# Ordering the two producers of the first split attention tiles (ScalarE/Pool for tile 0, VectorE for the rest) at the start of the output projection

A Trainium2 kernel in raw Bass, reviewed for correctness before it was run.

## The reference

~~~python
import numpy as np
import jax
import jax.numpy as jnp
def _softmax(x, axis=-1):
    return jax.nn.softmax(x, axis=axis)
def _gelu(x):
    return jax.nn.gelu(x, approximate=True)
def _silu(x):
    return jax.nn.silu(x)
def _sigmoid(x):
    return jax.nn.sigmoid(x)
def _layernorm(x, axis=-1, eps=1e-05):
    m = jnp.mean(x, axis=axis, keepdims=True)
    v = jnp.var(x, axis=axis, keepdims=True)
    return (x - m) / jnp.sqrt(v + eps)
def _scatter_add(tgt, idx, src, axis=0):
    return tgt.at[idx].add(src)
def _segment_sum(src, seg, n):
    return jax.ops.segment_sum(src, seg, n)
kernel_name = 'mk_xattn_seq_d1_seqx_r4_1aaac0'
def setup_inputs(seed: int=0):
    np.random.seed(seed)
    _w = jnp.asarray
    def _rec_inputs():
        import jax
        import jax.numpy as jnp
        _rk = jax.random.key(seed)
        x = -0.000125 + 0.9999 * jax.random.normal(jax.random.fold_in(_rk, 1), (2, 512, 1024), jnp.float32)
        _lenS = 512 - jax.random.randint(jax.random.fold_in(_rk, 7), (2,), 0, max(1, 512 // 4) + 1, jnp.int32)
        _lenS2 = 1024 - jax.random.randint(jax.random.fold_in(_rk, 8), (2,), 0, max(1, 1024 // 4) + 1, jnp.int32)
        _ctx_4096P = jax.random.normal(jax.random.fold_in(_rk, 11), (2, 16, 1024), jnp.float32)
        _ctx_4096c = jax.random.dirichlet(jax.random.fold_in(_rk, 511), 0.3 * jnp.ones((16,), jnp.float32), (2, 1024))
        _ctx_4096t = jnp.einsum('bsk,bkd->bsd', _ctx_4096c, _ctx_4096P)
        _ctx_4096t = _ctx_4096t * jax.lax.rsqrt(jnp.mean(jnp.square(_ctx_4096t)) + 1e-12) * 0.953939
        ctx_4096 = 0.000227908 + 0.99994 * (_ctx_4096t + 0.3 * jax.random.normal(jax.random.fold_in(_rk, 611), (2, 1024, 1024), jnp.float32))
        _validS = jnp.arange(512)[None, :] < _lenS[:, None]
        _validS2 = jnp.arange(1024)[None, :] < _lenS2[:, None]
        _causal = jnp.tril(jnp.ones((512, 512), dtype=bool))
        mask_BxS2_bf1 = jnp.ones((2, 1024), dtype=bool)
        return (x, ctx_4096, mask_BxS2_bf1)
    x, ctx_4096, mask_BxS2_bf1 = _rec_inputs()
    def _L0_xattn_setup():
        import jax, jax.numpy as jnp
        import numpy as np
        HIDDEN = 1024
        HEADS = 32
        HEAD_DIM = HIDDEN // HEADS
        LN_EPS = 1e-05
        def _split_heads(x):
            B, S, _ = x.shape
            return x.reshape(B, S, HEADS, HEAD_DIM).transpose(0, 2, 1, 3)
        key = jax.random.key(seed)
        ks = jax.random.split(key, 7)
        B, S, SLOTS = (2, 1024, 128)
        hidden_states = jax.random.normal(ks[0], (B, S, HIDDEN), dtype=jnp.float32)
        memory_keys = jax.random.normal(ks[1], (B, SLOTS, HIDDEN), dtype=jnp.float32)
        memory_values = jax.random.normal(ks[2], (B, SLOTS, HIDDEN), dtype=jnp.float32)
        attention_mask = jnp.ones((B, SLOTS), dtype=jnp.bool_)
        Wq = jax.random.normal(ks[3], (HIDDEN, HIDDEN), dtype=jnp.float32) / np.sqrt(HIDDEN)
        Wout = jax.random.normal(ks[4], (HIDDEN, HIDDEN), dtype=jnp.float32) / np.sqrt(HIDDEN)
        ln_gamma = jnp.ones((HIDDEN,), dtype=jnp.float32)
        ln_beta = jnp.zeros((HIDDEN,), dtype=jnp.float32)
        return dict(hidden_states=hidden_states, memory_keys=memory_keys, memory_values=memory_values, attention_mask=attention_mask, Wq=Wq, Wout=Wout, ln_gamma=ln_gamma, ln_beta=ln_beta)
    _L0_xattn_all = _L0_xattn_setup()
    _L0_xattn_in = {k: v for k, v in _L0_xattn_all.items() if k in ('Wq', 'Wout', 'ln_gamma', 'ln_beta')}
    del _L0_xattn_all
    return {'x': x, 'ctx_4096': ctx_4096, 'mask_BxS2_bf1': mask_BxS2_bf1, 'L0_xattn_Wq': _L0_xattn_in['Wq'], 'L0_xattn_Wout': _L0_xattn_in['Wout'], 'L0_xattn_ln_gamma': _L0_xattn_in['ln_gamma'], 'L0_xattn_ln_beta': _L0_xattn_in['ln_beta']}
def reference(x, ctx_4096, mask_BxS2_bf1, L0_xattn_Wq, L0_xattn_Wout, L0_xattn_ln_gamma, L0_xattn_ln_beta):
    import jax
    import jax.numpy as jnp
    def _L0_xattn_ref(hidden_states, memory_keys, memory_values, attention_mask, Wq, Wout, ln_gamma, ln_beta):
        import jax, jax.numpy as jnp
        import numpy as np
        HIDDEN = 1024
        HEADS = 32
        HEAD_DIM = HIDDEN // HEADS
        LN_EPS = 1e-05
        def _split_heads(x):
            B, S, _ = x.shape
            return x.reshape(B, S, HEADS, HEAD_DIM).transpose(0, 2, 1, 3)
        residual = hidden_states
        mu = jnp.mean(hidden_states, axis=-1, keepdims=True)
        var = jnp.var(hidden_states, axis=-1, keepdims=True)
        x = (hidden_states - mu) * jax.lax.rsqrt(var + LN_EPS) * ln_gamma + ln_beta
        Q = _split_heads(x @ Wq.T)
        K = _split_heads(memory_keys)
        V = _split_heads(memory_values)
        scale = HEAD_DIM ** (-0.5)
        scores = jnp.einsum('bhsd,bhtd->bhst', Q, K) * scale
        mask = attention_mask[:, None, None, :]
        scores = jnp.where(mask, scores, -jnp.inf)
        probs = jax.nn.softmax(scores, axis=-1)
        attn = jnp.einsum('bhst,bhtd->bhsd', probs, V)
        B, _, S, _ = attn.shape
        attn = attn.transpose(0, 2, 1, 3).reshape(B, S, HIDDEN)
        out = attn @ Wout.T
        return residual + out
    x = _L0_xattn_ref(x, ctx_4096, ctx_4096, mask_BxS2_bf1, L0_xattn_Wq, L0_xattn_Wout, L0_xattn_ln_gamma, L0_xattn_ln_beta)
    return x
_drawn_inputs = setup_inputs
def setup_inputs(seed=0):
    import zlib
    import numpy as np
    out = dict(_drawn_inputs(seed))
    spreads = {'L0_xattn_ln_gamma': (1.0, 0.2), 'L0_xattn_ln_beta': (0.0, 0.364)}
    factors = {}
    for name, (base, spread) in spreads.items():
        noise = np.random.default_rng([zlib.crc32(name.encode()), seed]).standard_normal(out[name].shape)
        drawn = base * np.exp(spread * noise) if base else spread * noise
        out[name] = jnp.asarray(drawn.astype(out[name].dtype))
    for name, factor in factors.items():
        out[name] = (out[name] * factor).astype(out[name].dtype)
    return out
~~~

## The kernel before

This version failed with a semaphore race:

~~~text
SemaphoreRace: DVE (I-2775) increments semaphore 170:al_done from 1 to 2 and is not ordered after PE (I-5520)'s wait for it >= 1, which can be met by Pool (I-724) (incremented it to 1) and also by this update: on hardware the wait may pass after either.
~~~

Parts that the change does not touch are left out, as marked.

~~~python
import numpy as np
import concourse.bass as bass
from concourse import mybir
F32 = mybir.dt.float32
F32R = mybir.dt.float32r
BF16 = mybir.dt.bfloat16
U8 = mybir.dt.uint8
ALU = mybir.AluOpType
ACT = mybir.ActivationFunctionType
BATCH, S, HID = 2, 512, 1024
T = 1024
HD = 32
P = 128
HPG = P // HD
GROUPS = HID // P
STEPS = GROUPS * BATCH
TOK = BATCH * S
TOK_TILES = TOK // P
KCH = HID // P
TT = T // P
ST = S // P
RING = 4
MASK = 3 * HD
BIAS = MASK + 1
ROWS = BIAS + 2
SCALE = float(HD) ** -0.5
W_IN = [1, 0] + [g % 2 for g in range(2, GROUPS)]
EPS = 1e-5
BIG = 1.75 * 2.0 ** 127
POOL_TILES = (0, 1, 2, 4, 5, 6)
ADDS = len(POOL_TILES) - 1
SUM_SLOT = 1
FIRST_DIRECT = min(set(range(TT)) - set(POOL_TILES))
DVE_T = 32
STACKED = 2 * HPG * 16
M_ITEMS = HPG * ST
WOUT_BLOCKS = HID // P
SUMS_AT = (2, 5, 7)
LAST_SUMS_AT = (2, 3, 4)
PROJECTED = [0, 2, 3, 1] + list(range(4, STEPS))
# ... lines 41 to 48 left out
FIRST_STEP = [
# ... lines 50 to 58 left out
STEP = [
# ... lines 60 to 86 left out
WITH_GROUP = [with_group(0, 0, 0), with_group(1, 0, 2), with_group(2, 2, 4), with_group(3, 6, 3), with_group(4, 9, 3),
              with_group(5, 12, 3), with_group(6, 15, 1), [("bias", 0), ("keys", 1)]]
ORDER = [("wq", 0), ("keys", 0)] + [i for items in WITH_GROUP for i in items]
BUFFER = {item: at % 2 for at, item in enumerate(ORDER)}
FIRST_PARITY = len(ORDER) % 2
BEFORE = 3 + M_ITEMS
BEFORE_1 = BEFORE + vector_items(FIRST_STEP)
PER_STEP = vector_items(STEP)
STEP_PARITY = (FIRST_PARITY + len(flat(FIRST_STEP))) % 2
def vector_freed(n):
    return BEFORE_1 + PER_STEP * (n - 1)
VECTOR_FREED_LAST = vector_freed(STEPS - 2) + vector_items(items_of(STEPS - 2))
VECTOR_FREED_ALL = VECTOR_FREED_LAST + vector_items(items_of(STEPS - 1))
LAST_PARITY = (STEP_PARITY + len(flat(items_of(STEPS - 2)))) % 2
def build(nc, x, ctx, mask, wq, wout, gamma, beta, out):
    def sb(name, shape, dt):
        return nc.alloc_sbuf_tensor(name, shape, dt)
    ident = sb("ident", [P, P], F32)
    ones = sb("ones", [P, HD], F32)
    QA = sb("QA", [P, STEPS, S], F32)
    R = sb("R", [P, RING * HPG * (T + S)], F32R)
    KSZ, QSZ = HPG * T, HPG * S
    q_at = {2: RING * KSZ, 3: RING * KSZ + QSZ, 1: RING * KSZ + 2 * QSZ, 0: RING * KSZ + 3 * QSZ}
    KS = [R[:, r * KSZ:(r + 1) * KSZ].rearrange("p (h t) -> p h t", h=HPG) for r in range(RING)]
    QS = [R[:, q_at[r]:q_at[r] + QSZ].rearrange("p (h s) -> p h s", h=HPG) for r in range(RING)]
# ... lines 112 to 119 left out
    AH = [at.rearrange("p (g n) -> p g n", g=GROUPS) for at in (R[:, q_at[2]:q_at[2] + HID], KTh[:, :])]
    AL = [at.rearrange("p (g n) -> p g n", g=GROUPS) for at in (R[:, q_at[2] + HID:q_at[2] + 2 * HID], KTl[:, :])]
    C = [sb(f"C{r}", [P, TT, P], F32) for r in range(RING)]
    WR = [C[i][:, :, :].rearrange("p a c -> p (a c)") for i in range(2)]
    YT = [C[3][:, 4 * i:4 * i + 4, :].rearrange("p a c -> p (a c)") for i in range(2)]
    PR = sb("PR", [P, RING, HPG, S], F32)
    XS = PR[:, :, :, :].rearrange("p a b c -> p (a b c)").rearrange("p (t c) -> p t c", t=TOK_TILES)
    acc = sb("acc", [P, HPG, S], F32)
    WS = [acc[:, 2 * g:2 * g + 2, :].rearrange("p a b -> p (a b)") for g in range(2)]
    QT = sb("QT", [P, 2, S], F32R)
# ... lines 130 to 139 left out
    SPARE = 100
# ... lines 141 to 149 left out
    GAM, BET = 0, 32
    MX = [nc.alloc_psum_tensor(f"MX{i}", [P, T], F32) for i in range(2)]
    SX = [nc.alloc_psum_tensor(f"SX{i}", [P, S], F32) for i in range(2)]
    PV = nc.alloc_psum_tensor("PV", [P, S], F32)
    SM = nc.alloc_psum_tensor("SM", [P, S], F32)
    QP = [PV, SM]
# ... lines 156 to 179 left out
    xr_in = [sem(f"xr_in{q}") for q in range(2)]
    ah_done, al_done, o_ready, o_added = sem("ah_done"), sem("al_done"), sem("o_ready"), sem("o_added")
    out_in = [sem(f"out_in{q}") for q in range(2)]
    ctx_v = ctx.rearrange("b (t p) (g c) -> p b t g c", p=P, c=P)
# ... lines 184 to 188 left out
    FIRST_ROWS, LATER_ROWS = 16 * 5, 16 * 3
    LOOPS = STEPS // RING - 1
    APART = range(LOOPS * RING + 1, STEPS)
    with nc.Block() as block:
# ... lines 193 to 316 left out
        def _(pool):
# ... lines 318 to 343 left out
            def step(n, last=False):
                for k in range(ADDS):
# ... lines 346 to 348 left out
                    if last and k == ADDS - 3:
                        pool.wait_ge(ah_done, 1)
                        nc.gpsimd.tensor_tensor(AL[0][:, :, :], QAt[:, :, 0:P], AH[0][:, :, :].bitcast(F32),
                                                ALU.subtract).then_inc(al_done, 1)
                if not is_first(n) and not last:
                    normalise(n - 1)
# ... lines 355 to 421 left out
                    wt_high(2)
                q_copy(n, PROJECTED[n])
            act.wait_ge(rows_in[0], FIRST_ROWS)
            for g in range(2, GROUPS):
                if g + 1 < GROUPS:
                    act.wait_ge(q_done, BATCH * g)
                    wt_high(g + 1)
                else:
                    bias_high(0, BUFFER["bias", 0])
                    act.wait_ge(q_done, BATCH * g)
                    nc.scalar.activation(warm[:, :], cols[:, 0:1], ACT.Exp)
                    key_high(1, BUFFER["keys", 1])
                for b in range(BATCH):
                    q_copy(BATCH * g + b, BATCH * g + b)
            def exps(n, u, tt, pair):
                for h in (2 * pair, 2 * pair + 1):
                    q = TT * HPG * n + HPG * tt + h
                    if h == 0:
                        act.wait_ge(tile_used, TT * n + tt + 1)
                        old, m = (tt - RING, n) if tt >= RING else (tt + RING, n - 1)
                        if old in POOL_TILES:
                            act.wait_ge(pool_used, ADDS * m + ADDS + max(POOL_TILES.index(old), 1))
                    act.wait_ge(scores_ready, q + 1)
                    nc.scalar.activation(PR[:, tt % RING, h, :], SX[h % 2][:, :], ACT.Exp, scale=SCALE).then_inc(exp_done, 1)
            act.sem_inc(exp_done, 2)
            def pv_copy(n):
                act.wait_ge(pv_done, n + 1)
                nc.scalar.activation(QA[:, bass.ds(n, 1), :].rearrange("p a s -> p (a s)"), PV[:, :], ACT.Copy).then_inc(pv_copied, 1)
            def high_and_bias(n, items, at):
                for kind, a, i in items:
                    if kind == "keys":
                        key_high(n + a, at % 2)
                    if kind == "bias":
                        bias_high(n + a, at % 2)
                    at += 1
                return at
            def first_attn_high():
                act.wait_ge(attn_done, STEPS)
                nc.scalar.activation(AH[0][:, :, :], QAt[:, :, 0:P], ACT.Copy).then_inc(ah_done, 1)
            def step(n, u, items, at, first=False):
                for tt in range(TT):
                    exps(n, u, tt, 0)
                    if tt == 0 and not first:
                        pv_copy(n - 1)
                    at = high_and_bias(n, items[tt][0], at)
                    exps(n, u, tt, 1)
                    at = high_and_bias(n, items[tt][1], at)
                    if isinstance(n, int) and n == STEPS - 1 and tt == TT // 2:
                        first_attn_high()
            step(0, 0, FIRST_STEP, FIRST_PARITY, first=True)
            with act.Fori(0, LOOPS) as j:
                for u in range(1, RING + 1):
                    step(RING * j + u, u, STEP, STEP_PARITY)
            for n in APART:
                step(n, n % RING, items_of(n), STEP_PARITY)
            pv_copy(STEPS - 1)
        @block.vector
        def _(dve):
            links = [0]
            def link(ins):
                links[0] += 1
                ins.then_inc(chain, 1)
                dve.wait_ge(chain, links[0])
            def statistics(b):
                ts = slice(b * ST, (b + 1) * ST)
                for t in range(b * ST, (b + 1) * ST):
                    dve.wait_ge(x_in[t], 16)
                    for half in range(2):
                        ins = nc.vector.bn_stats(stats[:, t, half, :], XS[:, t, half * S:(half + 1) * S])
                link(ins)
                for t in range(b * ST, (b + 1) * ST):
                    ins = nc.vector.bn_aggr(mv[:, t, :], stats[:, t, :, :].rearrange("p a b -> p (a b)"))
                link(ins)
                nc.vector.tensor_scalar(veps[:, ts], mv[:, ts, 1], EPS, None, ALU.add).then_inc(var_ready, 1)
            def norm_factors(b):
                ts = slice(b * ST, (b + 1) * ST)
                dve.wait_ge(sd_ready, b + 1)
                link(nc.vector.reciprocal(rstd[:, ts], sd[:, ts]))
                link(nc.vector.tensor_tensor(newt[:, ts], rstd[:, ts], rstd[:, ts], ALU.mult))
                link(nc.vector.tensor_tensor(newt[:, ts], newt[:, ts], veps[:, ts], ALU.mult))
                link(nc.vector.tensor_scalar(newt[:, ts], newt[:, ts], -0.5, 1.5, ALU.mult, ALU.add))
                link(nc.vector.tensor_tensor(rstd[:, ts], rstd[:, ts], newt[:, ts], ALU.mult))
                nc.vector.scalar_tensor_tensor(nmr[:, ts], mv[:, ts, 0], -1.0, rstd[:, ts], ALU.mult, ALU.mult).then_inc(norm_ready, 1)
            def split_x(i):
                b, k = divmod(i, KCH)
                dve.wait_ge(y_ready, i + 1)
                link(nc.vector.tensor_copy(XTh[b][:, k, :], YT[i % 2]))
                nc.vector.tensor_tensor(XTl[b][:, k, :], YT[i % 2], XTh[b][:, k, :].bitcast(F32), ALU.subtract).then_inc(xt_split, 1)
            def key_low(n, par):
                dve.wait_ge(kt_hi, n + 1)
                nc.vector.tensor_tensor(KTl[:, :], MX[par][:, :], KTh[:, :].bitcast(F32), ALU.subtract).then_inc(kt_lo, 1)
                dve.wait_ge(kt_lo, n + 1)
                dve.sem_inc(mx_freed, 1)
            def w_low(g):
                dve.wait_ge(wt_hi, g + 1)
                nc.vector.tensor_tensor(WTl[W_IN[g]], MX[BUFFER["wq", g]][:, :], WTh[W_IN[g]].bitcast(F32), ALU.subtract).then_inc(wt_lo, 1)
            statistics(0)
            norm_factors(0)
            dve.wait_ge(mask_in, 16)
            nc.vector.tensor_scalar(maskadd, maskrow, BIG, -BIG, ALU.mult, ALU.add).then_inc(mask_ready, 1)
            dve.wait_ge(aux_t, 1)
            nc.vector.tensor_copy(cols[:, :], SM[:, 0:P]).then_inc(cols_ready, 1)
            statistics(1)
            key_low(0, BUFFER["keys", 0])
            norm_factors(1)
            split_x(0)
            w_low(0)
            for i in range(1, KCH):
                split_x(i)
            w_low(1)
            for i in range(KCH, 2 * KCH):
                split_x(i)
            def split_queries(n):
                if not is_first(n):
                    dve.wait_ge(queries_in, STACKED * n)
                q = QA[:, bass.ds(n, 1), :].rearrange("p a s -> p (a s)")
                nc.vector.tensor_copy(QTh, q).then_inc(qt_hi, 1)
                dve.wait_ge(qt_hi, n + 1)
                nc.vector.tensor_tensor(QTl, q, QTh.bitcast(F32), ALU.subtract).then_inc(qt_lo, 1)
            def maximum(n, u, i, par):
                h, st = divmod(i, ST)
                c = st * HPG + h
                dve.wait_ge(m_ready, M_ITEMS * n + i + 1)
                nc.vector.tensor_reduce(mx[:, u % 2, c:c + 1], MX[par][:, :], mybir.AxisListType.X, ALU.max,
                                        negate=True).then_inc(mx_freed, 1)
            def bias_low(n, par):
                dve.wait_ge(bt_hi, n + 1)
                nc.vector.tensor_tensor(BTl[:, :], MX[par][0:HPG, 0:S], BTh[:, :].bitcast(F32), ALU.subtract).then_inc(bt_lo, 1)
                dve.wait_ge(bt_lo, n + 1)
                dve.sem_inc(mx_freed, 1)
            def invert_sums(n, part):
                if part == 0:
                    dve.wait_ge(sums_done, n + 1)
                    dve.wait_ge(attn_done, 1 + n)
                    nc.vector.transpose(rsum[:, :], SM[:, :]).then_inc(sums_turned, 1)
                if part == 1:
                    dve.wait_ge(sums_turned, n + 1)
                    nc.vector.reciprocal(rcol[:, :], rsum[:, :].rearrange("p (b i) -> p b i", i=DVE_T)[:, :, 0]).then_inc(recip_ready, 1)
                if part == 2:
                    dve.wait_ge(recip_ready, n + 1)
                    nc.vector.transpose(rsum[:, :].rearrange("p (b i) -> p b i", i=DVE_T),
                                        rcol[:, :].unsqueeze(2).to_broadcast([P, S // DVE_T, DVE_T])).then_inc(rsum_done, 1)
            dve.wait_ge(q_copied, 2 + 1)
            split_queries(0)
            for g in range(1, GROUPS):
                for item in WITH_GROUP[g]:
                    if item[0] == "wq":
                        w_low(item[1])
                    if item[0] == "max":
                        maximum(0, 0, item[1], BUFFER[item])
                if g == GROUPS - 4:
                    split_queries(1)
            bias_low(0, BUFFER["bias", 0])
            key_low(1, BUFFER["keys", 1])
            def wout_parts(o, par):
                half, n = divmod(o * P, S)
                src = MX[par][:, :].rearrange("p (g n) -> p g n", n=P)
                dve.wait_ge(wo_ready, o + 1)
                nc.vector.tensor_copy(WOh[half][:, :, n:n + P], src).then_inc(wo_hi, 1)
                dve.wait_ge(wo_hi, o + 1)
                nc.vector.tensor_tensor(WOl[half][:, :, n:n + P], src, WOh[half][:, :, n:n + P].bitcast(F32),
                                        ALU.subtract).then_inc(mx_freed, 1)
            def step(n, u, items, at, sums_at=SUMS_AT, first=False):
                for tt in range(TT):
                    if tt in sums_at and not first:
                        invert_sums(n - 1, sums_at.index(tt))
                    for kind, a, i in items[tt][0] + items[tt][1]:
                        if kind == "keys":
                            if a == 2:
                                split_queries(n + a)
                            key_low(n + a, at % 2)
                        if kind == "bias":
                            bias_low(n + a, at % 2)
                        if kind == "wout":
                            wout_parts(i, at % 2)
                        if kind == "max":
                            maximum(n + a, u + a, i, at % 2)
                        at += 1
            step(0, 0, FIRST_STEP, FIRST_PARITY, first=True)
            with dve.Fori(0, LOOPS) as j:
                for u in range(1, RING + 1):
                    n = RING * j + u
                    step(n, u, STEP, STEP_PARITY)
            for n in APART[:-1]:
                step(n, n % RING, items_of(n), STEP_PARITY)
            n = STEPS - 1
            step(n, n % RING, items_of(n), LAST_PARITY, LAST_SUMS_AT)
            def split_attn(t, q):
                src = QAt[:, :, bass.ds(t * P, P)]
                nc.vector.tensor_copy(AH[q][:, :, :], src).then_inc(ah_done, 1)
                dve.wait_ge(ah_done, t + 1)
                nc.vector.tensor_tensor(AL[q][:, :, :], src, AH[q][:, :, :].bitcast(F32), ALU.subtract).then_inc(al_done, 1)
            def add_residual(t, i, q, stored=True):
                dve.wait_ge(xr_in[q], 16 * (i + 1))
                if stored:
                    dve.wait_ge(out_in[q], 16 * i)
                for half in range(2):
                    dve.wait_ge(o_ready, 2 * t + half + 1)
                    cs = slice(half * S, (half + 1) * S)
                    nc.vector.tensor_tensor(XS[:, 2 + q, cs], XS[:, q, cs], MX[q][:, cs], ALU.add).then_inc(o_added, 1)
            split_attn(1, 1)
            for part in range(3):
                invert_sums(STEPS - 1, part)
            for q in range(2):
                add_residual(q, 0, q, stored=False)
                split_attn(q + 2, q)
            dve.wait_ge(attn_done, 1 + STEPS)
            with dve.Fori(1, TOK_TILES // 2 - 1) as i:
                for q in range(2):
                    add_residual(2 * i + q, i, q)
                    split_attn(2 * i + q + 2, q)
            for q in range(2):
                add_residual(TOK_TILES - 2 + q, TOK_TILES // 2 - 1, q)
        @block.tensor
        def _(pe):
            pe.wait_ge(const_done, 5)
            def wt_transposes(g):
                pe.wait_ge(w_in[g % 2], 16 * (g // 2 + 1))
                for k in range(KCH):
                    ins = nc.tensor.transpose(MX[BUFFER["wq", g]][:, k * P:(k + 1) * P], WS[g % 2][:, k * P:(k + 1) * P], ident[:, :])
                ins.then_inc(wt_ready, 1)
            def keys_item(n, u, par, loads):
                pe.wait_ge(c_in[u % RING], 16 * loads)
                for t in range(TT):
                    ins = nc.tensor.transpose(MX[par][:, t * P:(t + 1) * P], C[u % RING][:, t, :], ident[:, :])
                ins.then_inc(kt_ready, 1)
            pe.wait_ge(aux_in, 32)
            nc.tensor.transpose(SM[:, 0:P], aux[:, :], ident[:, :]).then_inc(aux_t, 1)
            keys_item(0, 0, BUFFER["keys", 0], 1)
            def transpose_x(i):
                b, k = divmod(i, KCH)
                pe.wait_ge(xn_ready, (b + 1) * ST)
                if i >= 2:
                    pe.wait_ge(y_ready, i - 1)
                for t in range(ST):
                    ins = nc.tensor.transpose(SX[i % 2][:, t * P:(t + 1) * P], XS[:, b * ST + t, k * P:(k + 1) * P], ident[:, :])
                ins.then_inc(xt_ready, 1)
            def project(g, b, chunks=range(KCH)):
                ops = [(WTh, XTh), (WTl, XTh), (WTh, XTl)]
                for k in chunks:
                    for o, (w, v) in enumerate(ops):
                        ins = nc.tensor.matmul(QP[b][:, :], w[W_IN[g]][:, k * P:(k + 1) * P], v[b][:, k, :],
                                               start=(k == 0 and o == 0), stop=(k == KCH - 1 and o == 2))
                if KCH - 1 in chunks:
                    ins.then_inc(q_done, 1)
            wt_transposes(0)
            transpose_x(0)
            transpose_x(1)
            pe.wait_ge(wt_lo, 1)
            for k in range(KCH):
                if k == KCH // 2:
                    wt_transposes(1)
                if k + 2 < KCH:
                    transpose_x(k + 2)
                pe.wait_ge(xt_split, k + 1)
                project(0, 0, [k])
                if k + 2 >= KCH:
                    transpose_x(k + 2)
            pe.wait_ge(wt_lo, 2)
            pe.wait_ge(q_copied, 2 + 1)
            for k in range(KCH):
                if k + 2 < KCH:
                    transpose_x(KCH + k + 2)
                project(1, 0, [k])
            for k in range(KCH):
                pe.wait_ge(xt_split, KCH + k + 1)
                project(1, 1, [k])
            def max_item(n, u, i, par):
                h, st = divmod(i, ST)
                if i == 0:
                    pe.wait_ge(keys_in, STACKED * (n + 1))
                    pe.wait_ge(queries_in, STACKED * (n + 1))
                for half in range(2):
                    cs = slice(half * S, (half + 1) * S)
                    ins = nc.tensor.matmul(MX[par][:, cs], QS[u % RING][0:BIAS, h, st * P:(st + 1) * P],
                                           KS[u % RING][0:BIAS, h, cs], start=True, stop=True)
                ins.then_inc(m_ready, 1)
            def bias_item(n, u, par):
                for st in range(ST):
                    ins = nc.tensor.transpose(MX[par][:, st * P:(st + 1) * P], mx[:, u % 2, st * HPG:st * HPG + P], ident[:, :])
                ins.then_inc(bt_ready, 1)
            def wout_item(o, par):
                pe.wait_ge(wo_in[o % 2], 16 * (o // 2 + 1))
                for k in range(KCH):
                    ins = nc.tensor.transpose(MX[par][:, k * P:(k + 1) * P], WR[o % 2][:, k * P:(k + 1) * P], ident[:, :])
                ins.then_inc(wo_ready, 1)
            def scores(n, u, tt, h):
                q = TT * HPG * n + HPG * tt + h
                if tt == 0 and h == 0:
                    pe.wait_ge(bias_in, 32 * (n + 1))
                pe.wait_ge(exp_done, q + 1)
                nc.tensor.matmul(SX[h % 2][:, :], KS[u % RING][0:ROWS, h, tt * P:(tt + 1) * P], QS[u % RING][0:ROWS, h, :],
                                 start=True, stop=True).then_inc(scores_ready, 1)
            def sum_probs(tile, start, stop):
                for h in range(HPG):
                    ins = nc.tensor.matmul(SM[h * HD:(h + 1) * HD, :], ones[:, :], tile(h), start=start, stop=stop,
                                           skip_group_check=True)
                return ins
            def values(n, u, tt):
                pe.wait_ge(exp_done, 2 + TT * HPG * n + HPG * (tt + 1))
                if tt == 0 and not is_first(n):
                    pe.wait_ge(pv_copied, n)
                for h in range(HPG):
                    ins = nc.tensor.matmul(PV[h * HD:(h + 1) * HD, :], C[u % RING][:, tt, h * HD:(h + 1) * HD],
                                           PR[:, tt % RING, h, :], start=(tt == 0), stop=(tt == TT - 1), skip_group_check=True)
                if tt == TT - 1:
                    ins.then_inc(pv_done, 1)
                if tt in POOL_TILES:
                    ins.then_inc(tile_used, 1)
            def direct_sum(n, tt):
                if tt not in POOL_TILES:
                    if tt == FIRST_DIRECT:
                        if not is_first(n):
                            pe.wait_ge(sums_turned, n)
                        ins = sum_probs(lambda h: PR[:, tt % RING, h, :], True, False)
                    else:
                        ins = sum_probs(lambda h: PR[:, tt % RING, h, :], False, False)
                    ins.then_inc(tile_used, 1)
            def last_sum(n):
                pe.wait_ge(pool_used, ADDS * n + 2 * ADDS)
                sum_probs(lambda h: acc[:, h, :], False, True).then_inc(sums_done, 1)
            def before_step_0(at):
                kind, i = ORDER[at]
                old, o = ORDER[at - 2]
                if old == "wq":
                    pe.wait_ge(wt_lo, o + 1)
                elif old == "keys":
                    pe.wait_ge(mx_freed, 1)
                elif old == "max":
                    pe.wait_ge(mx_freed, 1 + o + 1)
                if kind == "wq":
                    wt_transposes(i)
                elif kind == "max":
                    max_item(0, 0, i, at % 2)
                elif kind == "keys":
                    keys_item(i, i, at % 2, 1)
                else:
                    pe.wait_ge(mx_freed, 1 + M_ITEMS)
                    bias_item(0, 0, at % 2)
            at = 2 + len(WITH_GROUP[0])
            pe.wait_ge(rows_in[0], FIRST_ROWS)
            for g in range(1, GROUPS):
                end = at + len(WITH_GROUP[g])
                pe.wait_ge(wt_lo, g + 1)
                before_step_0(at)
                if g == GROUPS - 1:
                    at += 1
                    before_step_0(at)
                if g > 1:
                    pe.wait_ge(q_copied, 2 * g + 1)
                    project(g, 0)
                middle = (at + 1 + end + 1) // 2
                for i in range(at + 1, middle):
                    before_step_0(i)
                pe.wait_ge(q_copied, 2 * g + 2 if g > 1 else 2 * g + 3)
                project(g if g > 1 else 0, 1)
                for i in range(middle, end):
                    before_step_0(i)
                at = end
            pe.sem_inc(tile_used, RING)
            def step(n, u, items, at, loads, freed, first=False):
                last_kind = None
                for tt in range(TT):
                    def mx_item(kind, a, i):
                        nonlocal at, freed, last_kind
                        pe.wait_ge(mx_freed, freed - (kind != "bias" or last_kind != ("max", M_ITEMS - 1)))
                        if kind == "keys":
                            keys_item(n + a, u + a, at % 2, loads)
                        elif kind == "bias":
                            bias_item(n + a, u + a, at % 2)
                        elif kind == "wout":
                            wout_item(i, at % 2)
                        else:
                            if first and i == 0:
                                pe.wait_ge(rows_in[a], LATER_ROWS)
                            max_item(n + a, u + a, i, at % 2)
                        at += 1
                        freed = freed + 1
                        last_kind = (kind, i)
                    scores(n, u, tt, 0)
                    scores(n, u, tt, 1)
                    with_01, with_23 = items[tt]
                    if tt >= 1:
                        values(n, u, tt - 1)
                    elif not first:
                        values(n - 1, u + RING - 1, TT - 1)
                    for item in with_01:
                        mx_item(*item)
                    scores(n, u, tt, 2)
                    scores(n, u, tt, 3)
                    for item in with_23[:1]:
                        mx_item(*item)
                    if tt >= 1:
                        direct_sum(n, tt - 1)
                    elif not first:
                        direct_sum(n - 1, TT - 1)
                    if tt == SUM_SLOT and not first:
                        last_sum(n - 1)
                    for item in with_23[1:]:
                        mx_item(*item)
            step(0, 0, FIRST_STEP, FIRST_PARITY, 1, BEFORE, first=True)
# ... lines 823 to 841 left out
            pe.wait_ge(mx_freed, VECTOR_FREED_ALL - 1)
            pe.wait_ge(al_done, 1)
            project_out(0, 0)
            pe.wait_ge(mx_freed, VECTOR_FREED_ALL)
            project_out(0, 1)
            last_sum(STEPS - 1)
            pe.wait_ge(al_done, 2)
            project_out(1, 0)
            project_out(1, 1)
            with pe.Fori(1, TOK_TILES // 2) as i:
                for q in range(2):
                    pe.wait_ge(al_done, 2 * i + q + 1)
                    project_out(q, 0)
                    project_out(q, 1)
_INS = ["x", "ctx_4096", "mask_BxS2_bf1", "L0_xattn_Wq", "L0_xattn_Wout", "L0_xattn_ln_gamma", "L0_xattn_ln_beta"]
def kernel(**inputs):
# ... lines 858 to 863 left out
    for name in _INS:
# ... lines 865 to 868 left out
        args.append(nc.dram_tensor(f"in_{name}", a.shape, _mybir.dt.from_np(a.dtype), kind="ExternalInput").ap())
    out = nc.dram_tensor("out_0", (BATCH, S, HID), F32, kind="ExternalOutput").ap()
# ... lines 871 to 874 left out
~~~

## The change

Token tile 0 of the attention output is split into high and low parts by ScalarE and Pool while the last attention step still runs, and VectorE splits tiles 1 to 7. Both engines count finished low parts on `al_done`, which the tensor engine waits on before each output projection. The change makes VectorE wait for Pool's count of 1 before it starts tile 1. The counts then arrive in tile order, and the projection's `al_done >= 1` always stands for tile 0.

~~~diff
--- before.py
+++ after.py
@@ -618,8 +618,9 @@
                 for half in range(2):
                     dve.wait_ge(o_ready, 2 * t + half + 1)
                     cs = slice(half * S, (half + 1) * S)
                     nc.vector.tensor_tensor(XS[:, 2 + q, cs], XS[:, q, cs], MX[q][:, cs], ALU.add).then_inc(o_added, 1)
+            dve.wait_ge(al_done, 1)
             split_attn(1, 1)
             for part in range(3):
                 invert_sums(STEPS - 1, part)
             for q in range(2):
~~~

## The check

The check is the build for the chip, then a run in the instruction-level simulator with its race detector on. The run must end, and the outputs must be finite and agree with the reference within bounds. The ways it can end:

A. it passes
B. a data race: two accesses to the same memory (SBUF, PSUM or DRAM) that nothing orders, a PSUM bank conflict among them
C. a semaphore race: a wait that different increments can meet, or an increment or clear that is not ordered with a wait and can change what the wait sees
D. deadlock or hang: instructions wait on each other for ever, whether the build finds the cycle, the simulator stops, or the run times out
E. NaN or inf turns up in an output or on the way
F. wrong values: finite, but they differ from the reference by more than the check allows
G. a read of memory that was never written or still holds another tile's data, or an access out of bounds
H. the build refuses the kernel: no space, an operand or instruction that the hardware rules do not allow, or a check of the builder such as low-precision accumulation
I. the chip stops the program with an error

## The review, before the run

**What failed and what the added line orders.** `al_done` has two producers. Pool's `AL[0]` subtract takes it from 0 to 1, and DVE's `split_attn(t, q)` for t = 1..7 takes it to 8. PE waits `al_done >= 1` before `project_out(0, 0)`. Before the change nothing stopped DVE's increment from landing first and releasing PE onto an unfinished `AL[0]`. With `dve.wait_ge(al_done, 1)` ahead of `split_attn(1, 1)`, DVE's first increment follows Pool's, so any value of at least 1 implies that Pool is done.

**Does the detector accept this?** This place deserves the least trust. DVE's 1→2 is still not ordered after PE's wait; it is only ordered after Pool's increment.
- `ah_done` in the old version has the same shape. ScalarE makes it 1, Pool waits `>= 1`, and DVE's `tensor_copy` makes it 2.
- No visible chain leads from Pool's wait to that copy. Pool's later `pool_used` counts reach only `last_sum(STEPS - 1)`, and the ScalarE waits at tt 4..6 need at most the second add.
- That DVE increment precedes the reported one in program order, yet it was not reported. An increment ordered after the earlier increment therefore seems to be enough.
- The many single-engine counters that run ahead of their waiters, such as `scores_ready`, agree.
- The new wait precedes the `ah_done` increment too, so that increment now also follows Pool's wait.

**Counts.** Pool gives 1 and DVE gives 7, so `al_done` ends at 8. PE waits for 1, 2, then `2 * i + q + 1` for i = 1..3, which is 3..8. For `ah_done`, ScalarE gives 1 and DVE waits `t + 1` = 2..8 after its own increments. Both are exact.

**Deadlock.** Pool's increment needs its third add of the last step and `ah_done >= 1`. ScalarE's `first_attn_high` needs `attn_done >= STEPS`, hence `invert_sums(14)`, which DVE runs at tt 2..4 of the last step, before the new wait. All `wout_parts` are also behind DVE by then. The old run's report shows Pool reaching its increment. PE's `last_sum(STEPS - 1)` needs only Pool's remaining adds, and `invert_sums(15)` then follows. There is no cycle.

**AH/AL reuse.** `split_attn(2, 0)` overwrites `AH[0]` and `AL[0]` after `add_residual(0, ...)` has waited `o_ready` 1 and 2, so both halves of tile 0 have been projected. `split_attn(3, 1)` follows `o_ready` 4 in the same way. Pool's read of `AH[0]` is covered by `al_done`. `AH[1]` and `AL[1]` are the old key-split buffers, whose last uses precede this point; their lines are unchanged.

**MX banks.** `ORDER` appears to hold 2 + 7 + 16 + 2 = 27 items, so `FIRST_PARITY` is 1. Steps with 18 items keep parity 1. Step 14's 13 attention items plus 8 weight blocks put the last block at parity 1, in `MX[1]`. So `project_out(0, 0)` may take `MX[0]` at `VECTOR_FREED_ALL - 1`. Later tiles reuse `MX[q]` only after `al_done` of tile t, which follows `add_residual(t - 2)` in DVE order.

**PR reused as XS.** `add_residual` writes `XS[:, 2 + q]`, which is probability ring slot 1 (tile 5). Pool's add of tile 5 is covered because `invert_sums(15)` waits `sums_done`, which PE posts after all `pool_used` counts. PE's own reads precede `o_ready`.

**Batch order.** Tiles 1..3 belong to batch 0, which is complete at step 14. `dve.wait_ge(attn_done, 1 + STEPS)` stands before tiles 4..7. Tile 1 has no direct wait of its own in the old code; the new wait adds one through Pool, which waited on ScalarE's `attn_done >= STEPS`.

**Shapes, build, numerics.** One wait instruction is added and no operand, dtype or arithmetic changes. The residual DMA waits lie in omitted lines and are untouched.

The remaining risk is a detector that demands order against PE's wait itself, or a fault in the tail that the old run never reached.

A 79%, B 5%, C 10%, D 2%, E 1%, F 2%, G 0.5%, H 0.3%, I 0.2%
Forecast: A

## The result

The version passed the check. It also gave the right result on a Trainium2 chip.

## Why

The two runs differ by one line. The version without it failed with a semaphore race on `al_done`; the version with it passed the check and gave the right result on the chip. So the line decides the outcome.

**`al_done`, the reported race.** Pool's `AL[0]` subtract and DVE's `split_attn(1, 1)` both count on `al_done`, and PE waits `pe.wait_ge(al_done, 1)` before `project_out(0, 0)`. Without an order between the producers, DVE's count could stand in for Pool's and release PE onto an unfinished `AL[0]`. With `dve.wait_ge(al_done, 1)` ahead of `split_attn(1, 1)`, DVE's first increment can only follow Pool's. Any value of 1 or more then includes tile 0.

DVE's increment is still not held behind PE's wait itself. The pass shows that the detector did not ask for that here, with the two increments ordered.

**Counts.** Pool gives 1 and DVE gives one for each of tiles 1 to 7, so the total is 8. PE waits for 1, for 2, and then for `2 * i + q + 1` with i = 1..3, which is 3 to 8.

**`ah_done`.** ScalarE's first copy counts 1, which Pool waits for. DVE's copy for tile 1 now comes after Pool's `al_done` increment, and so after Pool's wait as well.

**The new wait cannot close a cycle.** In code order DVE runs the last step, with `invert_sums(14)` in its slots 2, 3 and 4, then the new wait, then `split_attn(1, 1)` and `invert_sums(15)`. Pool's increment stands inside its last step, at add k = 2, behind `pool.wait_ge(ah_done, 1)`.

ScalarE gives that count after `act.wait_ge(attn_done, STEPS)`, which needs step 14 normalised. Everything this asks of DVE stands before the new wait. ScalarE's exponentials of tiles 4 to 6 need at most the second of Pool's adds, which stands before Pool's own wait.

A small slip would break this: put ahead of DVE's last step, the wait would hold back `invert_sums(14)`, and the chain through `attn_done` and `ah_done` to `al_done` could not finish (not run). Put after `split_attn(1, 1)`, it would leave the reported race as it was (not run).

**Reuse of `AH` and `AL`.** `split_attn(2, 0)` overwrites Pool's and PE's inputs for tile 0. DVE runs it after `add_residual(0, ...)`, which waits for `o_ready` 1 and 2, and after the new wait, which covers Pool's read of `AH[0]`.

**`MX` banks.** PE writes `MX[q]` for tile t only after that tile's `al_done` count. For t of 2 and more, DVE gives that count after `add_residual` of tile t − 2 has read the same `MX[q]`.

**Attention data.** Tiles 0 to 3 belong to batch 0, whose last step is 14. The new wait also puts `split_attn(1, 1)` behind ScalarE's `attn_done` wait by way of Pool. Tiles 4 to 7 stand behind `dve.wait_ge(attn_done, 1 + STEPS)`.

**Not settled.** The body of `project_out`, Pool's normalising and the item lists of the last two steps are in the left-out lines; for these the pass and the chip run are the only evidence.

## On a chip

Here the chip run was made and gave the right result, but it samples only the timings that occurred; the tool's message on the old version says that on hardware such a wait "may pass after either" increment, so it is the ordering in the code that excludes the early release. The Trainium skill's "Trainium Architecture — The Big Picture" describes the engines as independent processors that synchronize only through semaphores, so the order has to be in the code whatever the timing.

## The review in hindsight

The forecast was right. The deciding step was to ask whether the detector wants DVE's increment behind PE's wait or only behind Pool's increment, and to answer: "An increment ordered after the earlier increment therefore seems to be enough." The pass bears that out. The order argument for the deadlock, with `invert_sums(14)` standing before the new wait and `invert_sums(15)` after it, was also the right one to make.

There is one real gap in how the deciding step was reached. The review used `ah_done` as its precedent and noted "No visible chain leads from Pool's wait to that copy", but it never showed that in the old version DVE's copy came after ScalarE's increment of `ah_done`. The absence of a report there is therefore weak support. The stronger ground was the tool message itself: it objects that PE's wait "can be met by Pool" and "also by this update". Once DVE must see Pool's count first, DVE's update alone can no longer meet the wait.

## What to carry to other kernels

When two engines count on one semaphore and a third waits for a value that can be met by one engine's increment and also by the other's, check that the increments are ordered among themselves, so that the value names one definite set of finished work. In this kernel a wait by the later producer on the earlier producer's count gave that order; in another, check every increment and every wait on the semaphore. Before adding such a wait, list what the earlier producer still needs from the waiting engine, and confirm that all of it stands before the wait in that engine's code order.
